# A change to a kernel

A Trainium2 kernel in raw Bass. Each change is traced through the code before it is run; then its result is given, and at the end why.

## The inputs

From the reference program:

~~~python
kernel_name = 'mk_sandwich_d1_jaxref_r8_84cd4a'
~~~

The reference program's inputs, by name, type and shape:

~~~text
L0_attn_x: float32 [8, 512, 128]
L0_attn_norm_g: float32 [128]
L0_attn_norm_b: float32 [128]
L0_attn_Wq: float32 [128, 1024]
L0_attn_Wkv: float32 [128, 2048]
L0_attn_q_scale: float32 [64]
L0_attn_k_scale: float32 [64]
L0_attn_null_kv: float32 [16, 4, 64]
L0_attn_Wout: float32 [1024, 128]
L0_ffn_weight: float32 [128, 128]
L0_ffn_bias: float32 [128]
~~~

## The kernel

This version passes the check below. Parts that the changes do not touch are left out, as marked.

~~~python
from contextlib import ExitStack
import concourse.bass as bass
from concourse import mybir
F32 = mybir.dt.float32
F32R = mybir.dt.float32r
ALU = mybir.AluOpType
ACT = mybir.ActivationFunctionType
AX = mybir.AxisListType
B, N, DIM = 8, 512, 128
H, DH, NNULL = 16, 64, 2
PAIRS = H // 2
TT = N // 128
# ... lines 13 to 22 left out
EPS = 1e-5
# ... lines 24 to 69 left out
class Body:
    def __init__(self, b, first=False, last=False):
        self.b, self.first, self.last = b, first, last
# ... lines 73 to 80 left out
    def _at(self, bank, key):
        if key in self.uses[bank]:
            return self.start[bank] + self.uses[bank].index(key)
        before = self.before[bank]
        return self.start[bank] - (len(before) - before.index((key[0], key[1] + self.shift)))
    def w(self, *key):
        bank = next(i for i, uses in enumerate(self.uses) if key in uses)
# ... lines 88 to 90 left out
    def late(self, u):
        return self.start[1] + sum(len(slot(LATE, s, self.first, self.last)) for s in range(u))
    def n(self, *key):
        return self._at(TURN, key)
    def place(self, table, u):
        return slot(table, u, self.first, self.last)
    def closing(self, u):
        return END_FIRST.get(u, []) if self.first else []
    def ahead(self, v):
        return v < PAIRS or not self.last
    def behind(self, v):
        return v >= 0 or not self.first
    def pair(self, v):
        return self.b * PAIRS + v
class Prologue(Body):
    def __init__(self):
        self.b, self.first, self.last = -1, False, False
# ... lines 108 to 110 left out
class Tail(Body):
    def __init__(self):
        last = Body(B - 1, last=True)
        self.b, self.first, self.last = B - 1, False, True
        self.uses, self.before, self.shift = USES_TAIL, last.uses, 0
        self.start = [s + len(u) for s, u in zip(last.start, last.uses)]
def every_batch(eng, prologue, body, tail):
    prologue(Prologue())
    body(Body(0, first=True))
    with eng.Fori(1, B - 1) as b:
        body(Body(b))
    body(Body(B - 1, last=True))
    tail(Tail())
def wait_apart(eng, sem, value, carrier):
# ... lines 125 to 132 stand in the diff
    maxima = nc.dram_tensor("maxima", (B * PAIRS, 2, N), F32, kind="Internal").ap()
    v_ends = nc.dram_tensor("v_ends", (B, NNULL, H * DH), F32, kind="Internal").ap()
    with ExitStack() as ctx:
        def sb(name, shape, dt=F32):
            return ctx.enter_context(nc.sbuf_tensor(name, shape, dt))
        def split(name, shape):
            return [sb(f"{name}_{part}", shape, F32R) for part in ("hi", "lo")]
        def psum(name, shape):
            return ctx.enter_context(nc.psum_tensor(name, shape, F32))
        def sem(name):
            return ctx.enter_context(nc.semaphore(name))
# ... lines 144 to 149 stand in the diff
        wf_sb, wdT = sb("wf_sb", [128, 128]), sb("wdT", [128, 128])
        bias_sb = sb("bias_sb", [128, DIM])
        g_sb, b_sb = sb("g_sb", [128, 1]), sb("b_sb", [128, 1])
        qs_sb, ks_sb, qk_scale = sb("qs_sb", [128, 1]), sb("ks_sb", [128, 1]), sb("qk_scale", [128, 1])
        null_k, null_sq = sb("null_k", [128, PAIRS, NNULL]), sb("null_sq", [128, PAIRS, NNULL])
        null_r = sb("null_r", [128, PAIRS, NNULL])
        null_v = sb("null_v", [128, H * DH])
        x_in = sb("x_in", [128, TT, DIM])
        x1 = sb("x1", [128, TT, DIM])
# ... lines 159 to 172 stand in the diff
        q_hi, q_lo = [[sb(f"q_{part}{s}", [128, N], F32R) for s in range(2)] for part in ("hi", "lo")]
        k_rows = sb("k_rows", [128, PAIRS * KEYS], F32R)
        q_rows = [sb(f"q_rows{s}", [128, N], F32R) for s in range(2)]
        v_sb = sb("v_sb", [128, KT, H * DH])
        r_s = sb("r_s", [128, N])
        sq = sb("sq", [128, 2, N])
        ss, ln_ss, r_tok = sb("ss", [128, 4 * TT]), sb("ln_ss", [128, 4 * TT]), sb("r_tok", [128, 4 * TT])
        qn, kn = [sb(name, [128, TT, 256]) for name in ("qn", "kn")]
        probs_sb = [sb(f"probs{s}", [128, 2, PW]) for s in range(2)]
        probs = [[t[:, h, :] for h in range(2)] for t in probs_sb]
        added = [[sb(f"added{s}{h}", [128, QN[1]]) for h in range(2)] for s in range(2)]
        heads = sb("heads", [128, PAIRS, N])
        w_in = heads[:, 0:6, :].rearrange("p (w a) n -> p w (a n)", w=3)
        y_sb, u_sb, tmp = (sb(n, [128, TT, DIM]) for n in ("y_sb", "u_sb", "tmp"))
        amax, scl, rscl = sb("amax", [128, TT * 4]), sb("scl", [128, TT * 4]), sb("rscl", [128, TT * 4])
        g_x, g_s, g_h, g_y = (sb(n, [128, N]) for n in ("g_x", "g_s", "g_h", "g_y"))
        scale_rows, large = sb("scale_rows", [1, 2 * DH]), sb("large", [1, 1])
        is_large = sb("is_large", [1, 1], mybir.dt.int32)
        def flat(t):
            return t[:].rearrange("p t d -> p (t d)")
        wd_sb, xd, xdT, xnT_f, out_sb = g_y[:, 0:128], g_y[:], flat(u_sb), flat(tmp), g_s
        ps_scores = psum("ps_scores", [128, 4, 512])
# ... lines 195 to 199 left out
        x_loaded, x1_loaded, out_stored = sem("x_loaded"), sem("x1_loaded"), sem("out_stored")
# ... lines 201 to 214 left out
        weighted, headed = sem("weighted"), sem("headed")
        y_summed = sem("y_summed")
        step = sem("step")
        var_ready, rstd_ready, var_ln = sem("var_ready"), sem("rstd_ready"), sem("var_ln")
        fvar_ready, frstd_ready, fvar_ln = sem("fvar_ready"), sem("frstd_ready"), sem("fvar_ln")
        normed = sem("normed")
# ... lines 221 to 230 stand in the diff
        pool_waited, dve_waited = sem("pool_waited"), sem("dve_waited")
        scales_in, found, large_found = sem("scales_in"), sem("found"), sem("large_found")
        s_dist_in, s_loaded, s_step = sem("s_dist_in"), sem("s_loaded"), sem("s_step")
        s_var, s_rstd, s_turn, s_turned = sem("s_var"), sem("s_rstd"), sem("s_turn"), sem("s_turned")
        s_features, s_projected = sem("s_features"), sem("s_projected")
# ... lines 236 to 238 left out
        s_x, s_xT, s_xnT = x1, flat(u_sb), flat(y_sb)
        s_wq, s_wk = g_x[:, 0:128], g_x[:, 128:256]
        s_q, s_k = probs[0][0][:, 0:N], probs[0][1][:, 0:N + NNULL]
        s_qr, s_kr = probs[1][0][:, 0:N], probs[1][1][:, 0:N + NNULL]
        s_dist, s_biased = v_sb[:, 0, 0:DIST], v_sb[:, 1, 0:N + NNULL]
        s_slopes, s_max, s_neg = amax[:, 0:2], scl[:, 0:2 * TT], rscl[:, 0:2 * TT]
        S_LOADS = 8
        S_ROUNDS = B * PAIRS
        S_STEPS = 31
        def each_pair(eng, one):
            with eng.Fori(0, B) as b:
# ... lines 250 to 258 left out
        HALF = [slice(0, DH), slice(DH, 128)]
        BIAS = [slice(0, PAD + 1), slice(DH, DH + PAD + 1)]
        block = ctx.enter_context(nc.Block())
        @block.sync
        def _(sp):
# ... lines 264 to 267 left out
            for i, t in enumerate((q_scale, k_scale)):
                sp.dma_start(scale_rows[:, DH * i:DH * i + DH], t.rearrange("(a n) -> a n", a=1)).then_inc(scales_in, 16)
            sp.dma_start(x_in[:], one(x_t, 0)).then_inc(x_loaded, 16)
# ... lines 271 to 279 left out
            for b in range(B):
                sp.dma_start(x_ends[NNULL * b:NNULL * b + NNULL, :], x[b, N - NNULL:N, :]).then_inc(ends_in, 16)
            sp.dma_start(w_in[:, 2, :], wkv[:, 1024:2048]).then_inc(weights_in[2], 16)
            sp.dma_start(wf_sb[:], weight).then_inc(late_in, 16)
            sp.dma_start(bias_sb[:], bias.partition_broadcast(128)).then_inc(late_in, 16)
# ... lines 285 to 288 left out
            def search():
                nulls = null_kv.rearrange("h c (d a) -> h c d a", a=1)
                sp.dma_start(s_dist, c_dist).then_inc(s_dist_in, 16)
                def one_pair(b, u, i):
# ... lines 293 to 295 left out
                    for half in range(2):
                        for n in range(NNULL):
                            src = nulls[bass.ds(u * 2 + half, 1), 2 * n].rearrange("h d a -> (h d) a")
# ... lines 299 to 302 left out
                    for half in range(2):
                        sp.dma_start(maxima[bass.ds(i, 1), half].rearrange("a (t p) -> p (a t)", p=128),
                                     s_neg[:, TT * half:TT * half + TT], allow_slow_non_contiguous=True).then_inc(s_stored, 16)
# ... lines 306 to 308 left out
            def store(b):
                sp.dma_start(one(out_t, b), out_sb[:].rearrange("p (t d) -> p t d", d=DIM)).then_inc(out_stored, 16)
            def store_ends(c, k):
                n, bank = c.w("e", k)
                sp.wait_ge(work_evacuated[bank], n + 1)
                cols = slice(512 * k, 512 * k + 512)
                sp.dma_start(v_ends.rearrange("b n d -> (b n) d")[:, cols], v_sb[0:ENDS, KT - 1, cols]) \
                    .then_inc(v_ends_out[k], 16)
            def load_ends(c, b, k):
                sp.wait_ge(weighted, c.pair(0) + 4 if k == 0 else c.pair(0))
                sp.wait_ge(v_ends_out[k], 16)
                cols = slice(512 * k, 512 * k + 512)
                sp.dma_start(v_sb[0:NNULL, KT - 1, cols], v_ends[bass.ds(b, 1), :, cols].rearrange("b n d -> (b n) d")) \
                    .then_inc(v_ends_in[k], 16)
            def load_x1(b):
                sp.dma_start(x1[:], one(x_t, b)).then_inc(x1_loaded, 16)
            def prologue(c):
                load_x1(0)
            def body(c):
                if not c.first:
                    load_ends(c, c.b, 1)
                if not c.last:
                    sp.wait_ge(normed, c.b * 2 + 1)
                    sp.dma_start(x_in[:], one(x_t, c.b + 1)).then_inc(x_loaded, 16)
# ... lines 333 to 340 left out
            def tail(c):
                for k in range(2):
                    sp.wait_ge(out_ready, B + k)
                    sp.dma_start(out_t[B - 1, :, 2 * k:2 * k + 2, :],
                                 out_sb[:, 256 * k:256 * k + 256].rearrange("p (t d) -> p t d", d=DIM)).then_inc(out_stored, 16)
                sp.wait_ge(out_stored, 16 * (B + 1))
# ... lines 347 to 352 stand in the diff
                    pool.dma_start(null_k[HALF[half], :, n], null4[0, half, n], allow_slow_non_contiguous=True) \
                        .then_inc(null_in, 16)
            pool.memset(null_v[:], 0.0).then_inc(cleared, 1)
            for t in [t[:] for t in xlnT]:
                pool.memset(t[:, 0:NNULL].bitcast(F32), 0.0)
# ... lines 358 to 360 left out
            for s, loaded in enumerate((rows_in, rows_late)):
                pairs = slice(0, 2) if s == 0 else slice(2, PAIRS)
# ... lines 363 to 366 left out
            def mask(c, u, j):
                for half in range(2):
# ... lines 369 to 373 left out
                    for kt in CHUNKS[j]:
                        if kt > 0:
                            width = min(128, QN[kt])
                            tk = p[:, PCOL[kt]:PCOL[kt] + width]
                            last = pool.affine_select(out=tk, in_=tk, compare_op=ALU.is_ge, fill=0.0,
                                                      base=0, pattern=[[1, width]], channel_multiplier=-1)
                    if j == 1:
                        last.then_inc(masked_early, 1)
                    if j == NC - 1:
                        last.then_inc(masked, 1)
            def add_first(c, u):
                if c.behind(u - 2):
                    pool.wait_ge(work_filled[TURN], c.n("sum", u - 2) + 1)
                for half in range(2):
                    p, a = probs[u % 2][half], added[u % 2][half]
                    pool.wait_ge(masked_early, c.pair(u) * 2 + half + 1)
                    pool.tensor_tensor(a[:], p[:, Q0[1]:N], p[:, PCOL[1]:PCOL[1] + QN[1]], ALU.add).then_inc(adding, 1)
            def add_rest(c, u):
                for half in range(2):
                    p, a = probs[u % 2][half], added[u % 2][half]
                    pool.wait_ge(masked, c.pair(u) * 2 + half + 1)
                    for kt in range(2, KT):
                        at = Q0[kt] - Q0[1]
                        pool.wait_ge(adding, c.pair(u) * 6 + half * 2 + kt)
# ... lines 398 to 404 left out
            def set_rows(c, v):
                if not isinstance(c, Prologue):
                    wait_apart(pool, scored, (c.pair(v) - 1) * 2 * NC, pool_waited)
                with pool.If(large_flag > 0):
                    for half in range(2):
                        row = DH * half + MAX_ROW
                        pool.dma_start(q_rows[v % 2][row:row + 1, :], maxima[bass.ds(c.pair(v), 1), half]).then_inc(max_in, 16)
                    wait_apart(pool, max_in, c.pair(v) * 32 + 32, pool_waited)
# ... lines 413 to 430 left out
        def _(act):
            act.preload_act_table_set("natural_log_exp_and_others")
            def search():
                def one_pair(b, u, i):
                    for k in range(2):
                        act.wait_ge(s_var, i * 2 + k + 1)
                        act.activation(lnv[:], var[:], ACT.Ln).then_inc(s_ln, 1)
                        act.wait_ge(s_ln, i * 3 + k + 1)
                        act.activation(rstd[:], lnv[:], ACT.Exp, scale=-0.5).then_inc(s_rstd, 1)
# ... lines 440 to 442 left out
                    act.activation(s_kr[:, 0:NNULL], ps_work[:, 0, 0:NNULL], ACT.Ln).then_inc(s_ln, 1)
                    act.wait_ge(s_ln, i * 3 + 3)
                    act.activation(s_qr, s_qr, ACT.Exp, scale=-0.5)
                    act.activation(s_kr, s_kr, ACT.Exp, scale=-0.5).then_inc(s_roots, 1)
                each_pair(act, one_pair)
            if_large(act, search)
            def exps(c, u, j):
# ... lines 450 to 454 left out
                act.activation(probs_sb[v % 2][:, :, p0:p0 + CW[j]], ps_scores[:, k % 4:k % 4 + 2, 0:CW[j]], ACT.Exp) \
                    .then_inc(exped, 2)
            def squares(c, u):
                if isinstance(c, Prologue) and u > 5:
                    act.wait_ge(early_filled, u - 5)
                    act.wait_ge(reduced, u - 5)
                    src = ps_scores[:, 2 * (u - 6):2 * (u - 6) + 2, :]
                else:
                    act.wait_ge(work_filled[0], c.tok(u) + 1)
                    src = ps_work[:, 0:2, :]
                act.activation(sq[:], src, ACT.Square).then_inc(squared, 1)
            def roots(c, u):
                act.wait_ge(reduced, c.pair(u) + 4)
                act.activation(ln_ss[:], ss[:], ACT.Ln).then_inc(ss_ln, 1)
                act.wait_ge(ss_ln, c.pair(u) + 4)
                act.activation(r_tok[:], ln_ss[:], ACT.Exp, scale=-0.5).then_inc(rooted, 1)
            def root_sum(c, v):
                n = c.n("sum", v)
                act.wait_ge(work_filled[TURN], n + 1)
                act.activation(r_s[:], ps_work[:, TURN, :], ACT.Ln).then_inc(work_evacuated[TURN], 1)
                act.wait_ge(work_evacuated[TURN], n + 1)
                act.activation(r_s[:], r_s[:], ACT.Exp, scale=-1.0).then_inc(root_ready, 1)
            def high_q(c, v):
                n, bank = c.w("qT", v)
                act.wait_ge(work_filled[bank], n + 1)
                if not isinstance(c, Prologue):
                    act.wait_ge(scored, (c.pair(v) - 1) * 2 * NC)
                act.activation(q_hi[v % 2][:], ps_work[:, bank, :], ACT.Copy, scale=qk_scale[:, 0:1]).then_inc(q_high, 1)
            def high_k(c, v):
                n, bank = c.w("kT", v)
# ... lines 485 to 492 stand in the diff
                n, bank = c.w("xT", k)
                act.wait_ge(work_filled[bank], n + 1)
                if k == 0:
                    act.activation(xlnT[0][:, NNULL:NNULL + N], ps_work[:, bank, :], ACT.Copy).then_inc(x_high[0], 1)
                else:
                    act.activation(xnT_f, ps_work[:, bank, :], ACT.Identity, bias=b_sb[:, 0:1], scale=g_sb[:, 0:1]) \
                        .then_inc(work_evacuated[bank], 1)
                    act.wait_ge(work_evacuated[bank], n + 1)
                    act.activation(xnT[0][:], xnT_f, ACT.Copy).then_inc(x_high[1], 1)
            def evacuate_work(c, uses):
                for what, t in uses:
                    if what == "xT":
                        high_x(c, t)
                    if on_scalar(what, t):
                        n, bank = c.w(what, t)
                        cols = slice(512, 1024) if what == "v1" else slice(0, 512)
                        act.wait_ge(work_filled[bank], n + 1)
                        if what == "e":
                            act.wait_ge(v_ends_cleared, 1)
                            act.activation(v_sb[0:ENDS, KT - 1, 512 * t:512 * t + 512], ps_work[0:ENDS, bank, :], ACT.Copy) \
                                .then_inc(work_evacuated[bank], 1)
                            continue
                        act.activation(v_sb[:, t, cols], ps_work[:, bank, :], ACT.Copy).then_inc(work_evacuated[bank], 1)
            def split_weights(k, parts):
# ... lines 517 to 531 stand in the diff
                high_k(c, PAIRS)
                act.wait_ge(null_ready, 2)
                act.activation(null_r[:], null_sq[:], ACT.Ln).then_inc(null_ln, 1)
                act.wait_ge(null_ln, 1)
                act.activation(null_r[:], null_r[:], ACT.Exp, scale=-0.5).then_inc(null_r_ready, 1)
                roots(c, 6)
# ... lines 538 to 544 left out
                act.activation(endsT[0][:], ps_heads[:, AT_ENDS], ACT.Copy).then_inc(ends_high, 1)
                act.wait_ge(late_in, 16 * N_LATE)
            def body(c):
                for u in STEPS:
# ... lines 549 to 552 left out
                    if c.ahead(group_of(u)[1]):
                        squares(c, u)
                    exps(c, u, 0)
                    if c.ahead(u + 2):
                        high_k(c, u + 2)
# ... lines 558 to 564 stand in the diff
                    if c.behind(u - 1):
                        root_sum(c, u - 1)
                    evacuate_work(c, c.place(MIDDLE, u))
# ... lines 568 to 583 stand in the diff
            def search():
                def one_pair(b, u, i):
                    pe.wait_ge(s_turn, i + 1)
                    for k, src in enumerate((xln, xn)):
                        for t in range(TT):
                            mm = pe.transpose(ps_work[:, k, 128 * t:128 * t + 128], src[:, t, :], ident[:])
# ... lines 590 to 595 left out
                    pe.matmul(ps_heads[:], ones2[:], s_kr[:, NNULL:NNULL + N], start=True, stop=True)
                    pe.matmul(ps_work[:, 0, 0:NNULL], ones2[:], s_kr[:, 0:NNULL], start=True, stop=True).then_inc(s_summed, 1)
                    pe.wait_ge(s_operands, i + 1)
                    for half in range(2):
                        for t in range(TT):
                            n = half * TT + t
                            if n > 1:
                                pe.wait_ge(s_read, i * 2 * TT + n - 1)
                            q = s_q[HALF[half], 128 * t:128 * t + 128]
                            at = 2 * (n % 2)
                            pe.matmul(ps_scores[:, at, :], q, s_k[HALF[half], 0:N], start=True, stop=True)
                            pe.matmul(ps_scores[:, at + 1, 0:NNULL], q, s_k[HALF[half], N:N + NNULL],
# ... lines 608 to 623 left out
            def project(c, u):
                what, v = group_of(u)
                weights, src, lead = (w_q, xnT, 0) if what == "q" else (w_k, xlnT, NNULL)
                cols = slice(128 * (v % PAIRS), 128 * (v % PAIRS) + 256)
# ... lines 628 to 633 left out
                dst = ps_scores[:, 2 * (u - 6):2 * (u - 6) + 2, :] if early else ps_work[:, 0:2, :]
# ... lines 635 to 639 left out
            def turn(c, what, v):
                src, col = (qn if what == "qT" else kn), 128 * (v % 2)
# ... lines 642 to 647 left out
            def scores(c, u, j):
# ... lines 649 to 651 left out
                if j == 0:
# ... lines 653 to 655 left out
                    pe.wait_ge(rows_set, c.pair(u) + 1)
# ... lines 657 to 659 left out
                for kt in CHUNKS[j]:
                    at_keys = u * KEYS + 128 * kt
                    end = min(128 * kt + 128, KEYS)
                    tiles = [k_hi[:, u, 128 * kt:end], k_lo[:, u, 128 * kt:end],
# ... lines 664 to 673 left out
            def weigh(c, u):
# ... lines 675 to 680 left out
                if c.behind(u - 1):
                    pe.wait_ge(headed, k)
# ... lines 683 to 689 left out
            def sums(c, u):
                o = use_work(c, "sum", u)
                pe.wait_ge(summed, c.pair(u) * 2 + 2)
                for half in range(2):
                    pe.matmul(o[HALF[half], 0:Q0[1]], ones, probs[u % 2][half][:, 0:Q0[1]], start=True, stop=True)
                for half in range(2):
                    mm = pe.matmul(o[HALF[half], Q0[1]:], ones, added[u % 2][half][:], start=True, stop=True)
                mm.then_inc(work_filled[TURN], 1)
# ... lines 698 to 711 left out
            def turn_x(c, b, k):
                src = (xln, xn)[k]
# ... lines 714 to 723 left out
            def project_out(c, k):
                pe.wait_ge(headed, c.pair(0))
# ... lines 726 to 740 left out
            def prologue(c):
# ... lines 742 to 750 left out
                pe.transpose(ps_heads[:, AT_ENDS], x_ends[:], ident[0:ENDS, 0:ENDS]).then_inc(ends_turned, 1)
# ... lines 752 to 758 left out
            def fill(c, uses):
                for what, t in uses:
# ... lines 761 to 766 left out
                    if what == "yl":
                        o = use_work(c, "yl", t)
                        pe.wait_ge(headed, c.pair(PAIRS - 2))
# ... lines 770 to 780 left out
            def body(c):
                for u in STEPS:
# ... lines 783 to 794 left out
                    if c.last and u == PAIRS - 1:
# ... lines 796 to 798 left out
                    if c.behind(u - 1):
                        sums(c, u - 1)
# ... lines 801 to 806 left out
                        pe.wait_ge(work_evacuated[0], c.tok(u) + 1)
                    fill(c, c.place(LATE, u))
                    fill(c, c.closing(u))
                    if not (c.last and u == PAIRS - 1):
                        scores(c, u, 2)
# ... lines 812 to 819 stand in the diff
                        for i in range(2):
                            mm = add_out(ps_work[:, k, 128 * i:128 * i + 128], 2 * k + i, [v], True)
                        if v == PAIRS - 1:
                            mm.then_inc(y_summed, 1)
                pe.wait_ge(exped, B * PAIRS * 2 * NC)
                f = (ps_heads, ps_scores[:, 3, :])
# ... lines 826 to 829 left out
                pe.wait_ge(step, DVE_STEPS_PRO + DVE_STEPS_FIRST + (B - 2) * DVE_STEPS_LOOP + DVE_STEPS_SCALED)
                for i in range(12):
                    pe.matmul(ps_scores[:, 2, 0:128], ident[:], bias_sb[:], start=True, stop=True)
                for k in range(2):
                    pe.wait_ge(xd_ready, B + k)
                    for i in range(2):
                        at = 256 * k + 128 * i
                        mm = pe.transpose(ps_scores[:, k, 128 * i:128 * i + 128], xd[:, at:at + 128], ident[:])
                    mm.then_inc(xd_turned, 1)
                for k in range(2):
                    pe.wait_ge(xd_copied, k + 1)
                    for i in range(2):
                        at = 256 * k + 128 * i
                        mm = pe.matmul(f[k][:, 128 * i:128 * i + 128], xdT[:, at:at + 128], wdT[:], start=False, stop=(i == 1))
                    mm.then_inc(f_summed, 1)
            every_batch(pe, prologue, body, tail)
        @block.vector
        def _(dve):
            own = Steps(dve, step, dve_waited)
            stepped, settle = own.stepped, own.settle
# ... lines 850 to 854 left out
            dve.tensor_tensor(scale_rows[:, 0:DH], scale_rows[:, 0:DH], scale_rows[:, DH:2 * DH], ALU.mult).then_inc(found, 1)
# ... lines 856 to 859 left out
            def search():
# ... lines 861 to 864 left out
                def one_pair(b, u, i):
                    sown.start(i * S_STEPS)
                    dve.wait_ge(s_loaded, i * (16 * S_LOADS) + 16 * S_LOADS)
                    for k, (src, dst) in enumerate(((s_x, xln), (xln, xn))):
# ... lines 869 to 872 left out
                        dve.tensor_scalar(var[:], mv[:, :, 1], EPS, None, ALU.add).then_inc(s_var, 1)
                        dve.wait_ge(s_rstd, i * 2 + k + 1)
                        for t in range(TT):
                            ins_ = dve.tensor_scalar(dst[:, t, :], src[:, t, :], mv[:, t, 0:1], rstd[:, t:t + 1],
                                                     ALU.subtract, ALU.mult)
# ... lines 878 to 883 left out
                    dve.tensor_scalar(s_xnT, ps_work[:, 1, :], g_sb[:, 0:1], b_sb[:, 0:1], ALU.mult, ALU.add) \
# ... lines 885 to 887 left out
                    sdo(dve.tensor_copy(s_k[:, NNULL:NNULL + N], ps_work[:, 1, :]))
                    sdo(dve.tensor_tensor(s_qr, s_q, s_q, ALU.mult))
                    dve.tensor_tensor(s_kr, s_k, s_k, ALU.mult).then_inc(s_squares, 1)
                    dve.wait_ge(s_roots, i + 1)
                    sdo(dve.scalar_tensor_tensor(s_q, s_qr, 1e12, s_q, ALU.min, ALU.mult))
                    sdo(dve.tensor_scalar(s_q, s_q, qk_scale[:, 0:1], None, ALU.mult))
                    dve.scalar_tensor_tensor(s_k, s_kr, 1e12, s_k, ALU.min, ALU.mult).then_inc(s_operands, 1)
                    dve.wait_ge(s_dist_in, 16)
                    for half in range(2):
                        for t in range(TT):
                            n = half * TT + t
                            dve.wait_ge(s_scored, i * 2 * TT + n + 1)
                            at = 2 * (n % 2)
                            raw = ps_scores[:, at:at + 2, :].rearrange("p a n -> p (a n)")[:, 0:N + NNULL]
                            dist = s_dist[:, 384 - 128 * t:384 - 128 * t + N + NNULL]
                            dve.scalar_tensor_tensor(s_biased, dist, s_slopes[:, half:half + 1], raw,
                                                     ALU.mult, ALU.add).then_inc(s_read, 1)
                            dve.wait_ge(s_read, i * 2 * TT + n + 1)
                            sdo(dve.tensor_reduce(s_max[:, n:n + 1], s_biased, AX.X, ALU.max))
                    dve.tensor_scalar(s_neg, s_max, -1.0, None, ALU.mult).then_inc(s_maxima, 1)
# ... lines 908 to 910 left out
                dve.tensor_tensor(qk_scale[:], qs_sb[:], ks_sb[:], ALU.mult).then_inc(found, 1)
                dve.wait_ge(found, 3)
                dve.tensor_scalar(qk_scale[:], qk_scale[:], SCALE, None, ALU.mult).then_inc(found, 1)
                dve.wait_ge(found, 4)
                each_pair(dve, one_pair)
# ... lines 916 to 931 stand in the diff
                                             ALU.subtract, ALU.mult)
# ... lines 933 to 951 stand in the diff
                    .then_inc(ends_normed, 1)
            def ends_split():
                dve.wait_ge(ends_high, 1)
                dve.tensor_tensor(endsT[1][:], ps_heads[:, AT_ENDS], endsT[0][:], ALU.subtract).then_inc(ends_low, 1)
            def prep_xn(b):
                dve.wait_ge(rstd_ready, b * 2 + 2)
                standardise(xn, xln, mv, rstd).then_inc(normed, 1)
            def evacuate_x(c, k):
                mid = slice(NNULL, NNULL + N)
                if k == 0:
                    src = fetch(c, "xT", 0)
                    dve.wait_ge(x_high[0], c.b + 2)
                    dve.tensor_tensor(xlnT[1][:, mid], src, xlnT[0][:, mid], ALU.subtract).then_inc(evacuated(c, "xT", k), 1)
                else:
                    dve.wait_ge(x_high[1], c.b + 2)
                    dve.tensor_tensor(xnT[1][:], xnT_f, xnT[0][:], ALU.subtract).then_inc(xn_split, 1)
            def evacuate_v(c, what, t):
                half = int(what[1])
                cols = slice(512 * half, 512 * half + 512)
                src = fetch(c, what, t)
                if t == 0:
                    ins_ = dve.tensor_tensor(v_sb[:, 0, cols], src, null_v[:, cols], ALU.add)
                else:
                    ins_ = dve.tensor_copy(v_sb[:, t, cols], src)
                ins_.then_inc(evacuated(c, what, t), 1)
            def reduce_squares(c, u):
                dve.wait_ge(squared, c.pair(u) + 4)
                dve.tensor_reduce(ss[:], sq[:].rearrange("p w (g d) -> p (w g) d", d=DH), AX.X, ALU.add).then_inc(reduced, 1)
            def normalise(c, u):
                what, v = group_of(u)
                early = isinstance(c, Prologue) and u > 5
                dve.wait_ge(rooted, c.pair(u) + 4)
                if early:
                    dve.wait_ge(early_filled, u - 5)
                    src = ps_scores[:, 2 * (u - 6):2 * (u - 6) + 2, :]
                else:
                    fetch(c, "tok", u)
                    src = ps_work[:, 0:2, :]
# ... lines 990 to 992 left out
                dst = qn if what == "q" else kn
# ... lines 994 to 997 left out
            def split_k(c, v):
                u = v % PAIRS
                mid = slice(NNULL, NNULL + N)
                src = fetch(c, "kT", v)
                dve.wait_ge(k_high, c.pair(v) + 1)
                dve.tensor_tensor(k_lo[:, u, mid], src, k_hi[:, u, mid], ALU.subtract).then_inc(evacuated(c, "kT", v), 1)
            def split_q(c, v):
                s = v % 2
                src = fetch(c, "qT", v)
                dve.wait_ge(q_high, c.pair(v) + 1)
                dve.scalar_tensor_tensor(q_lo[s][:], src, qk_scale[:, 0:1], q_hi[s][:],
                                         ALU.mult, ALU.subtract).then_inc(evacuated(c, "qT", v), 1)
            def finish_heads(c, u):
                dve.wait_ge(root_ready, c.pair(u) + 1)
                dve.wait_ge(weighted, c.pair(u) + 1)
                dve.tensor_tensor(heads[:, u % PAIRS, :], ps_heads[:, :], r_s[:], ALU.mult).then_inc(headed, 1)
            def quantise_scale(src, width):
                nb = width // 32
                stepped(dve.tensor_reduce(amax[:, 0:nb], blocks(src), AX.X, ALU.max, apply_absolute_value=True))
                settle()
                stepped(dve.tensor_scalar(scl[:, 0:nb], amax[:, 0:nb], 1 / 7.5, 1e-30, ALU.mult, ALU.max))
                settle()
                stepped(dve.reciprocal(rscl[:, 0:nb], scl[:, 0:nb]))
                settle()
                stepped(dve.tensor_tensor(blocks(g_x[:, 0:width]), blocks(src), spread(rscl[:, 0:nb], nb), ALU.mult))
                settle()
            def quantise_step(width):
                exponent, gh = g_h[:, 0:width].bitcast(mybir.dt.int32), g_h[:, 0:width]
                stepped(dve.tensor_scalar(exponent, g_x[:, 0:width].bitcast(mybir.dt.int32), 0x7F800000, None,
                                          ALU.bitwise_and))
                settle()
                stepped(dve.tensor_scalar(gh, gh, 1.0, 1 / 16, ALU.max, ALU.mult))
                settle()
            def quantise_round(width):
                gx, gs, gh, gy = (g[:, 0:width] for g in (g_x, g_s, g_h, g_y))
                stepped(dve.scalar_tensor_tensor(gs, gh, 1.5 * 2 ** 24, gx, ALU.mult, ALU.add))
                settle()
                stepped(dve.scalar_tensor_tensor(gy, gh, -1.5 * 2 ** 24, gs, ALU.mult, ALU.add))
                settle()
                stepped(dve.tensor_tensor(gs, gy, gx, ALU.subtract))
                settle()
            def quantise_ties(width):
                gx, gs, gh, gy = (g[:, 0:width] for g in (g_x, g_s, g_h, g_y))
                stepped(dve.tensor_tensor(gs, gs, gh, ALU.is_equal))
                settle()
                stepped(dve.tensor_tensor(gs, gs, gh, ALU.mult))
                settle()
            def quantise_end(width, done):
                nb = width // 32
                gs, gy = g_s[:, 0:width], g_y[:, 0:width]
                stepped(dve.scalar_tensor_tensor(gy, gs, -2.0, gy, ALU.mult, ALU.add))
                settle()
                dve.tensor_tensor(blocks(gy), blocks(gy), spread(scl[:, 0:nb], nb), ALU.mult).then_inc(done, 1)
# ... lines 1051 to 1053 left out
                return a.rearrange("p (a e) -> p a e", e=1).to_broadcast([128, nb, 32])
            def finish_y(c, k):
                src = fetch(c, "y", k)
                dve.tensor_copy(flat(y_sb)[:, 256 * k:256 * k + 256], src[:, 0:256]).then_inc(evacuated(c, "y", k), 1)
                if k == 1:
# ... lines 1059 to 1065 stand in the diff
            def finish_x1(b):
                dve.wait_ge(x1_loaded, b * 16 + 16)
# ... lines 1068 to 1074 stand in the diff
                settle()
                if not (isinstance(b, int) and b == 0):
                    dve.wait_ge(out_stored, 16 * b)
                quantise_scale(flat(u_sb), N)
            def finish_f(c):
                n, bank = c.w("f", 0)
                dve.tensor_tensor(y_sb[:], fetch(c, "f", 0).rearrange("p (t d) -> p t d", d=DIM),
# ... lines 1082 to 1088 stand in the diff
                settle()
                dve.tensor_tensor(out_sb[:], flat(tmp), flat(x1), ALU.add).then_inc(out_ready, 1)
            def evacuate(c, uses):
                for what, t in uses:
                    if what in ("u0", "v0", "v1") and not on_scalar(what, t):
# ... lines 1094 to 1096 left out
                    if what == "xd":
                        dve.tensor_copy(xdT, fetch(c, "xd", 0)).then_inc(evacuated(c, "xd", 0), 1)
# ... lines 1099 to 1104 left out
            def low_weights(k, parts):
                dve.wait_ge(w_high, k + 1)
                dve.tensor_tensor(parts[1][:], w_in[:, k, :], parts[0][:], ALU.subtract).then_inc(w_low, 1)
            def prologue(c):
# ... lines 1109 to 1120 left out
                dve.tensor_tensor(null_sq[:], null_k[:], null_k[:], ALU.mult).then_inc(null_ready, 1)
                dve.wait_ge(consts_in, 16 * N_CONST)
                stepped(dve.tensor_tensor(qk_scale[:], qs_sb[:], ks_sb[:], ALU.mult))
                settle()
                dve.tensor_scalar(qk_scale[:], qk_scale[:], SCALE, None, ALU.mult).then_inc(qk_scaled, 1)
# ... lines 1126 to 1147 left out
            def body(c):
                own.start(DVE_STEPS_PRO if c.first else (c.b - 1) * DVE_STEPS_LOOP + (DVE_STEPS_PRO + DVE_STEPS_FIRST))
                for u in STEPS:
# ... lines 1151 to 1160 left out
                    if not c.last:
# ... lines 1162 to 1165 left out
                    if not c.first:
                        if u == 2:
                            scale_y(c.b - 1)
                        if u == 3:
                            start_xd(c.b - 1)
                    elif u == 3:
                        quantise_scale(wf_sb[:], 128)
                    width = 128 if c.first else N
# ... lines 1174 to 1185 left out
                    if not c.last and u == 1:
                        prep_xn(c.b + 1)
                if not c.first:
                    finish_out(c.b - 1)
                if c.first:
# ... lines 1191 to 1206 stand in the diff
                quantise_ties(N)
                stepped(dve.scalar_tensor_tensor(g_y[:], g_s[:], -2.0, g_y[:], ALU.mult, ALU.add))
                settle()
                for k in range(2):
                    half = g_y[:, 256 * k:256 * k + 256]
# ... lines 1212 to 1226 stand in the diff
class Steps:
    def __init__(self, eng, sem, carrier):
        self.carrier = carrier
        self.eng, self.sem, self.base, self.k = eng, sem, 0, 0
    def start(self, base):
        self.base, self.k = base, 0
    def stepped(self, ins):
        self.k += 1
        ins.then_inc(self.sem, 1)
    def settle(self, apart=False):
        if apart:
            wait_apart(self.eng, self.sem, self.base + self.k, self.carrier)
        else:
            self.eng.wait_ge(self.sem, self.base + self.k)
# ... lines 1241 to 1244 left out
def _constants():
# ... lines 1246 to 1252 left out
    keys = np.arange(N + NNULL)
    query = np.arange(N)[None, :] + NNULL
    krows = np.zeros((2, PAD + 1, PAIRS, N + NNULL), np.float32)
    qrows = np.zeros((PAD + 1, N), np.float32)
    krows[:, MAX_ROW, :, :] = 1.0
    for kt in range(KT):
        for n, part in enumerate(parts):
# ... lines 1260 to 1298 left out
~~~

## The check

Each version is built for the chip and then run in the instruction-level simulator with its race detector on. The run must end, and the outputs must be finite and agree with the reference within bounds. A version can fail by a data race, a semaphore race, a deadlock, NaN or inf, wrong values, a read of memory that it has not written, or a refusal by the build. The simulator fills memory that was never written with NaN and refuses most reads of bytes that still belong to an earlier tile.

## Change 1, to the kernel above

~~~diff
--- before.py
+++ after.py
@@ -125,8 +125,8 @@
     eng.wait_ge(sem, value)
     if not isinstance(value, int):
         eng.sem_inc(carrier, 1)
-DVE_STEPS_PRO, DVE_STEPS_FIRST, DVE_STEPS_LOOP = 20, 28, 56
-DVE_STEPS_SCALED = 63
+DVE_STEPS_PRO, DVE_STEPS_FIRST, DVE_STEPS_LOOP = 12, 20, 36
+DVE_STEPS_SCALED = 45
 def layer(nc, ins, out):
     (x, norm_g, norm_b, wq, wkv, q_scale, k_scale, null_kv, wout, weight, bias,
      c_ident, c_ones2, c_krows, c_qrows, c_dist, c_slopes) = ins
@@ -144,6 +144,7 @@
         ident = sb("ident", [128, 128])
         ones2 = sb("ones2", [128, 128])
         ones_sb = sb("ones", [128, 128])
+        eps_sb = sb("eps", [128, 1])
         ones = ones_sb[:, 0:DH]
         w_q, w_k, w_v = (split(n, [128, H * DH]) for n in ("w_q", "w_k", "w_v"))
         wout_sb = sb("wout_sb", [128, PAIRS, DIM])
@@ -159,14 +160,14 @@
         stats, mv = sb("stats", [128, TT, 6]), sb("mv", [128, TT, 2])
         var, lnv, rstd = sb("var", [128, TT]), sb("lnv", [128, TT]), sb("rstd", [128, TT])
         fstats, fmv = sb("fstats", [128, TT, 6]), sb("fmv", [128, TT, 2])
-        fvar, flnv, frstd = sb("fvar", [128, TT]), sb("flnv", [128, TT]), sb("frstd", [128, TT])
+        flnv, frstd = sb("flnv", [128, TT]), sb("frstd", [128, TT])
         xln, xn = sb("xln", [128, TT, DIM]), sb("xn", [128, TT, DIM])
         xlnT = split("xlnT", [128, KEYS])
         ENDS = B * NNULL
         AT_ENDS = slice(128, 128 + ENDS)
         x_ends = sb("x_ends", [ENDS, DIM])
         end_stats, end_mv = sb("end_stats", [ENDS, 6]), sb("end_mv", [ENDS, 2])
-        end_var, end_ln, end_rstd = (sb(n, [ENDS, 1]) for n in ("end_var", "end_ln", "end_rstd"))
+        end_ln, end_rstd = (sb(n, [ENDS, 1]) for n in ("end_ln", "end_rstd"))
         endsT = split("endsT", [128, ENDS])
         xnT = split("xnT", [128, N])
         k_hi, k_lo = split("k", [128, PAIRS, KEYS])
@@ -221,10 +222,11 @@
         xd_ready, out_ready = sem("xd_ready"), sem("out_ready")
         null_in, null_ln, null_r_ready = sem("null_in"), sem("null_ln"), sem("null_r_ready")
         xd_turned, xd_copied, f_summed = sem("xd_turned"), sem("xd_copied"), sem("f_summed")
+        eps_set, tiles_centred, tiles_scaled = sem("eps_set"), sem("tiles_centred"), sem("tiles_scaled")
         wd_ready, null_ready = sem("wd_ready"), sem("null_ready")
         qk_scaled = sem("qk_scaled")
         ends_in, ends_var, ends_logged, ends_rooted = sem("ends_in"), sem("ends_var"), sem("ends_logged"), sem("ends_rooted")
-        ends_stats, ends_mean = sem("ends_stats"), sem("ends_mean")
+        ends_stats = sem("ends_stats")
         ends_normed, ends_turned, ends_high, ends_low = sem("ends_normed"), sem("ends_turned"), sem("ends_high"), sem("ends_low")
         v_ends_cleared, v_ends_out = sem("v_ends_cleared"), [sem(f"v_ends_out{k}") for k in range(2)]
         v_ends_in = [sem(f"v_ends_in{k}") for k in range(2)]
@@ -347,6 +349,7 @@
             every_batch(sp, prologue, body, tail)
         @block.gpsimd
         def _(pool):
+            pool.memset(eps_sb[:], EPS).then_inc(eps_set, 1)
             null4 = null_kv.rearrange("(u a) (n c) d -> c a n d u", a=2, c=2)
             for half in range(2):
                 for n in range(NNULL):
@@ -485,8 +488,8 @@
                 act.wait_ge(work_filled[bank], n + 1)
                 act.activation(k_hi[:, v % PAIRS, NNULL:NNULL + N], ps_work[:, bank, :], ACT.Copy).then_inc(k_high, 1)
             def rstd_of(ready, k, v, ln, ln_done, dst, done):
-                act.wait_ge(ready, k + 1)
-                act.activation(ln[:], v[:], ACT.Ln).then_inc(ln_done, 1)
+                act.wait_ge(ready, (k + 1) * TT)
+                act.activation(ln[:], v[:, :, 1], ACT.Ln, bias=eps_sb[:, 0:1]).then_inc(ln_done, 1)
                 act.wait_ge(ln_done, k + 1)
                 act.activation(dst[:], ln[:], ACT.Exp, scale=-0.5).then_inc(done, 1)
             def high_x(c, k):
@@ -517,15 +520,18 @@
                 act.wait_ge(weights_in[k], 16)
                 act.activation(parts[0][:], w_in[:, k, :], ACT.Copy).then_inc(w_high, 1)
             def prologue(c):
-                rstd_of(var_ready, 0, var, lnv, var_ln, rstd, rstd_ready)
-                rstd_of(var_ready, 1, var, lnv, var_ln, rstd, rstd_ready)
+                rstd_of(var_ready, 0, mv, lnv, var_ln, rstd, rstd_ready)
+                rstd_of(var_ready, 1, mv, lnv, var_ln, rstd, rstd_ready)
                 split_weights(0, w_k)
                 act.wait_ge(cleared, 2)
                 high_x(c, 0)
                 act.wait_ge(consts_in, 16 * N_CONST)
                 high_x(c, 1)
                 split_weights(1, w_q)
-                rstd_of(ends_var, 0, end_var, end_ln, ends_logged, end_rstd, ends_rooted)
+                act.wait_ge(ends_var, 1)
+                act.activation(end_ln[:], end_mv[:, 1:2], ACT.Ln, bias=eps_sb[0:ENDS, 0:1]).then_inc(ends_logged, 1)
+                act.wait_ge(ends_logged, 1)
+                act.activation(end_rstd[:], end_ln[:], ACT.Exp, scale=-0.5).then_inc(ends_rooted, 1)
                 squares(c, 5)
                 roots(c, 5)
                 squares(c, 6)
@@ -558,7 +564,7 @@
                     if c.ahead(group_of(u)[1]):
                         roots(c, u)
                     if u in (2, 3, 7) and not c.first:
-                        rstd_of(fvar_ready, (c.b - 1) * 3 + (2, 3, 7).index(u), fvar, flnv, fvar_ln, frstd, frstd_ready)
+                        rstd_of(fvar_ready, (c.b - 1) * 3 + (2, 3, 7).index(u), fmv, flnv, fvar_ln, frstd, frstd_ready)
                     exps(c, u, 1)
                     if c.last and u == PAIRS - 1:
                         exps(c, u, 2)
@@ -568,16 +574,22 @@
                     evacuate_work(c, c.place(LATE, u))
                     evacuate_work(c, c.closing(u))
                     if u in (0, 1) and not c.last:
-                        rstd_of(var_ready, (c.b + 1) * 2 + u, var, lnv, var_ln, rstd, rstd_ready)
+                        rstd_of(var_ready, (c.b + 1) * 2 + u, mv, lnv, var_ln, rstd, rstd_ready)
+            def scale_half(k, dst):
+                act.wait_ge(tiles_centred, 2 * k + 2)
+                act.wait_ge(frstd_ready, (B - 1) * 3 + k + 1)
+                for t in (2, 3):
+                    act.activation(dst[:, t, :], dst[:, t, :], ACT.Copy, scale=frstd[:, t:t + 1]).then_inc(tiles_scaled, 1)
             def tail(c):
                 root_sum(c, PAIRS - 1)
-                for k in range(2):
-                    rstd_of(fvar_ready, (B - 1) * 3 + k, fvar, flnv, fvar_ln, frstd, frstd_ready)
+                for k, dst in enumerate((tmp, u_sb)):
+                    rstd_of(fvar_ready, (B - 1) * 3 + k, fmv, flnv, fvar_ln, frstd, frstd_ready)
+                    scale_half(k, dst)
                 for k in range(2):
                     act.wait_ge(xd_turned, k + 1)
-                    act.activation(xdT[:, 256 * k:256 * k + 256], ps_scores[:, k, 0:256], ACT.Copy) \
-                        .then_inc(xd_copied, 1)
-                rstd_of(fvar_ready, (B - 1) * 3 + 2, fvar, flnv, fvar_ln, frstd, frstd_ready)
+                    act.activation(xdT[:, 256 * k:256 * k + 256], ps_scores[:, k, 0:256], ACT.Copy).then_inc(xd_copied, 1)
+                rstd_of(fvar_ready, (B - 1) * 3 + 2, fmv, flnv, fvar_ln, frstd, frstd_ready)
+                scale_half(2, tmp)
             every_batch(act, prologue, body, tail)
         @block.tensor
         def _(pe):
@@ -812,8 +824,8 @@
                 if c.first:
                     pe.wait_ge(wout_in, 16)
             def tail(c):
+                sums(c, PAIRS - 1)
                 weigh(c, PAIRS - 1)
-                sums(c, PAIRS - 1)
                 for v in (PAIRS - 2, PAIRS - 1):
                     pe.wait_ge(headed, c.pair(v) + 1)
                     for k in range(2):
@@ -916,16 +928,14 @@
             if_large(dve, search)
             def evacuated(c, *key):
                 return work_evacuated[c.w(*key)[1]]
-            def layer_stats(src, st, agg, v, ready, filled_tiles=None):
+            def layer_stats(src, st, agg, ready, filled_tiles=None):
                 for t in range(TT):
                     if filled_tiles is not None:
                         dve.wait_ge(filled_tiles, t // 2 + 1)
                     stepped(dve.bn_stats(st[:, t, :], src(t)))
                 settle(apart=True)
                 for t in range(TT):
-                    stepped(dve.bn_aggr(agg[:, t, :], st[:, t, :]))
-                settle()
-                dve.tensor_scalar(v[:], agg[:, :, 1], EPS, None, ALU.add).then_inc(ready, 1)
+                    dve.bn_aggr(agg[:, t, :], st[:, t, :]).then_inc(ready, 1)
             def standardise(dst, src, agg, r, by_tile=False):
                 for t in range(TT):
                     last = dve.tensor_scalar(dst[:, t, :], src(t) if by_tile else src[:, t, :], agg[:, t, 0:1], r[:, t:t + 1],
@@ -933,19 +943,17 @@
                 return last
             def prep_stats(b):
                 dve.wait_ge(x_loaded, b * 16 + 16)
-                layer_stats(lambda t: x_in[:, t, :], stats, mv, var, var_ready)
+                layer_stats(lambda t: x_in[:, t, :], stats, mv, var_ready)
             def prep_xln(b):
                 dve.wait_ge(rstd_ready, b * 2 + 1)
                 standardise(xln, x_in, mv, rstd).then_inc(normed, 1)
                 dve.wait_ge(normed, b * 2 + 1)
-                layer_stats(lambda t: xln[:, t, :], stats, mv, var, var_ready)
+                layer_stats(lambda t: xln[:, t, :], stats, mv, var_ready)
             def ends_statistics():
                 dve.wait_ge(ends_in, 16 * B)
                 dve.bn_stats(end_stats[:], x_ends[:]).then_inc(ends_stats, 1)
                 dve.wait_ge(ends_stats, 1)
-                dve.bn_aggr(end_mv[:], end_stats[:]).then_inc(ends_mean, 1)
-                dve.wait_ge(ends_mean, 1)
-                dve.tensor_scalar(end_var[:], end_mv[:, 1:2], EPS, None, ALU.add).then_inc(ends_var, 1)
+                dve.bn_aggr(end_mv[:], end_stats[:]).then_inc(ends_var, 1)
             def ends_scale():
                 dve.wait_ge(ends_rooted, 1)
                 dve.tensor_scalar(x_ends[:], x_ends[:], end_mv[:, 0:1], end_rstd[:, 0:1], ALU.subtract, ALU.mult) \
@@ -1059,7 +1067,7 @@
                     for i in range(2):
                         n, bank = c.w("y", i)
                         dve.wait_ge(work_evacuated[bank], n + 1)
-                    layer_stats(lambda t: y_sb[:, t, :], fstats, fmv, fvar, fvar_ready)
+                    layer_stats(lambda t: y_sb[:, t, :], fstats, fmv, fvar_ready)
             def scale_y(b, y=lambda t: y_sb[:, t, :]):
                 dve.wait_ge(frstd_ready, b * 3 + 1)
                 stepped(standardise(tmp, y, fmv, frstd, True))
@@ -1068,7 +1076,7 @@
                 settle()
                 stepped(dve.tensor_tensor(x1[:], tmp[:], x1[:], ALU.add))
                 settle()
-                layer_stats(lambda t: x1[:, t, :], fstats, fmv, fvar, fvar_ready)
+                layer_stats(lambda t: x1[:, t, :], fstats, fmv, fvar_ready)
             def start_xd(b):
                 dve.wait_ge(frstd_ready, b * 3 + 2)
                 stepped(standardise(u_sb, x1, fmv, frstd))
@@ -1082,7 +1090,7 @@
                                   bias_sb[:].rearrange("p (a d) -> p a d", a=1).to_broadcast([128, TT, DIM]),
                                   ALU.add).then_inc(work_evacuated[bank], 1)
                 dve.wait_ge(work_evacuated[bank], n + 1)
-                layer_stats(lambda t: y_sb[:, t, :], fstats, fmv, fvar, fvar_ready)
+                layer_stats(lambda t: y_sb[:, t, :], fstats, fmv, fvar_ready)
             def finish_out(b):
                 dve.wait_ge(frstd_ready, b * 3 + 3)
                 stepped(standardise(tmp, y_sb, fmv, frstd))
@@ -1191,16 +1199,30 @@
                     own.check(DVE_STEPS_FIRST)
                 elif not c.last:
                     own.check(DVE_STEPS_LOOP)
+            def scale_halves(k, dst, src):
+                for t in (2, 3):
+                    dve.tensor_scalar(dst[:, t, :], src(t), fmv[:, t, 0:1], None, ALU.subtract).then_inc(tiles_centred, 1)
+                dve.wait_ge(frstd_ready, (B - 1) * 3 + k + 1)
+                for t in (0, 1):
+                    stepped(dve.tensor_scalar(dst[:, t, :], src(t), fmv[:, t, 0:1], frstd[:, t:t + 1],
+                                              ALU.subtract, ALU.mult))
             def tail(c):
                 finish_heads(c, PAIRS - 2)
                 finish_heads(c, PAIRS - 1)
                 def tiles_of(banks):
                     return lambda t: banks[t // 2][:, 128 * (t % 2):128 * (t % 2) + 128]
                 y = tiles_of((ps_work[:, 0, :], ps_work[:, 1, :]))
-                layer_stats(y, fstats, fmv, fvar, fvar_ready, y_summed)
-                scale_y(B - 1, y)
+                layer_stats(y, fstats, fmv, fvar_ready, y_summed)
+                dve.wait_ge(fvar_ready, ((B - 1) * 3 + 1) * TT)
+                scale_halves(0, tmp, y)
+                dve.wait_ge(tiles_scaled, 2)
                 finish_x1(B - 1)
-                start_xd(B - 1)
+                dve.wait_ge(fvar_ready, ((B - 1) * 3 + 2) * TT)
+                scale_halves(1, u_sb, lambda t: x1[:, t, :])
+                dve.wait_ge(tiles_scaled, 4)
+                settle()
+                dve.wait_ge(out_stored, 16 * (B - 1))
+                quantise_scale(flat(u_sb), N)
                 assert own.k == DVE_STEPS_SCALED, own.k
                 quantise_step(N)
                 quantise_round(N)
@@ -1212,15 +1234,14 @@
                     dve.tensor_tensor(blocks(half), blocks(half), spread(scl[:, 8 * k:8 * k + 8], 8), ALU.mult) \
                         .then_inc(xd_ready, 1)
                 f = tiles_of((ps_heads, ps_scores[:, 3, :]))
-                layer_stats(f, fstats, fmv, fvar, fvar_ready, f_summed)
-                dve.wait_ge(frstd_ready, (B - 1) * 3 + 3)
+                layer_stats(f, fstats, fmv, fvar_ready, f_summed)
+                dve.wait_ge(fvar_ready, ((B - 1) * 3 + 3) * TT)
+                scale_halves(2, tmp, f)
+                settle()
                 for k in range(2):
-                    tiles, cols = slice(2 * k, 2 * k + 2), slice(256 * k, 256 * k + 256)
-                    for t in (2 * k, 2 * k + 1):
-                        last = dve.tensor_scalar(tmp[:, t, :], f(t), fmv[:, t, 0:1], frstd[:, t:t + 1],
-                                                 ALU.subtract, ALU.mult)
-                    stepped(last)
-                    settle()
+                    cols = slice(256 * k, 256 * k + 256)
+                    if k == 1:
+                        dve.wait_ge(tiles_scaled, 6)
                     dve.tensor_tensor(out_sb[:, cols], flat(tmp)[:, cols], flat(x1)[:, cols], ALU.add).then_inc(out_ready, 1)
             every_batch(dve, prologue, body, tail)
     return nc
~~~

### Trace

1. Hunks in order.
   - Step constants go from 20/28/56/63 to 12/20/36/45.
   - `eps_sb` [128,1] is added; `fvar` and `end_var` are removed.
   - Semaphores `eps_set`, `tiles_centred` and `tiles_scaled` are added; `ends_mean` is removed.
   - gpsimd gains `pool.memset(eps_sb[:], EPS).then_inc(eps_set, 1)`.
   - `rstd_of` waits for `(k + 1) * TT` and reads `v[:, :, 1]` with bias `eps_sb`.
   - The prologue, the ends Ln/Exp pair and the body calls now pass `mv`, `fmv` or `end_mv`.
   - `scale_half` is added on scalar, and its tail is rewritten.
   - The tensor tail swaps `sums` and `weigh`.
   - `layer_stats` drops the add of EPS and puts the `ready` increment on each `bn_aggr`.
   - Vector gains `scale_halves`, and its tail stages are rewritten.

2. Are the step constants right? `layer_stats` now makes 4 steps, not 8.
   - Prologue: two calls, 20-8=12.
   - First body: two calls plus a weight quantisation of 4+2+3+2+1=12, so 8+12=20.
   - Loop body: five calls plus 16 other steps, so 20+16=36.
   - Last body: three calls plus 16, so 28. Tail up to the assert: 4 (y statistics), 2 (first halves), 1+4 (`finish_x1`), 2 (second halves) and 4 (`quantise_scale`) make 17. The sum is 45.
   
   The assert holds, and the tensor wait built from these constants matches.

3. Do the `ready` counts agree? `var_ready` rises by 4 per call. Call 0 reaches 4 against the wait for (0+1)*4, call 1 reaches 8, and the last fvar call, k=23, reaches 96 against 24*4. Only vector increments it. `ln_done` stays at k+1. `v[:, :, 1]` is [128,4], the shape of `lnv`. For the ends, one increment meets the wait for 1, and `eps_sb[0:ENDS, 0:1]` is [16,1]. These are legal scalar operands: bias is a per-partition pointer.

4. Does removing the EPS add leave vector reads of the mean unordered? In the bodies, `standardise` follows a wait on `rstd_ready` or `frstd_ready`, which follows the scalar read after all four `bn_aggr`. In the tail, vector waits `fvar_ready` for 22*4, 23*4 and 24*4 before the centring. Ordered.

5. `eps_sb`: who orders its write before its reads? The write is the pool memset, which increments `eps_set`. The reads are in `rstd_of`, first from `rstd_of(var_ready, 0, mv, ...)` in the scalar prologue, and in the ends Ln. Searching every changed line for `eps_set` finds its declaration and this increment only. Omitted lines are common to both versions and cannot wait on a semaphore that did not exist before. The waits before the first read are `act.wait_ge(ready, (k + 1) * TT)`, which vector increments from `bn_aggr` after `x_loaded`, a sync DMA. No pool increment is in that printed chain. `act.wait_ge(cleared, 2)`, which would follow the memset on pool, comes after both prologue `rstd_of` reads. The setup that produces the large flag is partly left out; its printed parts are sync loads of `scale_rows` and vector arithmetic with `found`, neither touching pool. The architecture page of the Trainium skill says engines run in parallel and synchronise only through semaphores. So a pool write and a scalar read of the same bytes have no order between them. In time the memset is pool's first instruction and the first Ln waits for a DMA of microseconds, so the value read is most likely 1e-5; the fault is the missing order, not NaN.

6. `scale_halves` and `scale_half`: stage 0 has vector writing `tmp[:, 2:4]`, with `tiles_centred` reaching 2. Scalar waits for 2, scales in place, and `tiles_scaled` reaches 2. Vector waits for 2 before `finish_x1`, whose settle covers tiles 0 and 1. Stage 1 repeats this on `u_sb` with 4 and 4. Stage 2 uses 6 and 6: `tmp` is rewritten only after the first-stage scalar writes were waited for. The first output half waits by `settle()`, the second also by `tiles_scaled` 6. The PSUM tiles y and f are read by vector alone here. Scalar waits `frstd_ready` for its own Exp. The old xdT contents in `u_sb` were consumed before the batch B-2 result was fetched. No cycle: vector centres before it waits for the roots. Closed.

7. The swap on tensor: what did the old order protect? `weigh(c, 7)` contains `if c.behind(u - 1): pe.wait_ge(headed, k)`. The definition of k is left out; with u=7 it fits `c.pair(7)`=63, the head product of pair 62. `sums(c, 7)` used to follow it and raise `work_filled[TURN]`, which releases `root_sum(c, 7)`. That function writes `r_s` with only the wait `work_filled[TURN] >= n + 1`. The reader of the old `r_s` is `finish_heads(c, PAIRS - 2)`, run in the vector tail.

8. After the swap, does another line order that read before the write? `sums(c, 7)` waits `use_work` and `summed` >= 128. The last visible earlier use of TURN is sum 6, evacuated by scalar. `summed` comes from pool, after masks of exps already issued in the body. The first vector increment after the read in `finish_heads(6)` is `headed` = 63; the printed waits for it are in `weigh(7)`, now later, and the v loop, later still. `yl` waits for `c.pair(6)`=62, one too few. `finish_heads(6)` stands behind `finish_out(B - 2)` on vector, so scalar may overwrite `r_s` first. This is a second unordered pair, resting on pool's omitted lines not waiting for `headed`.

9. Can the swap deadlock? `sums(7)` needs pool's adds, which need probs 7, whose scores were issued in the last body. None of the printed waits needs `weigh(7)`. It does not hang.

10. Weighing: counts, shapes and handovers of the split scaling hold. Two orderings are missing: `eps_sb` (pool write against scalar read, since nothing waits `eps_set`) at the first statistic, and `r_s` (vector read against scalar write) in the tail. The first is met earliest and on every schedule, because it needs no timing to be unordered. The forecast is a data race, reported on `eps_sb` first; values would probably have been right for that buffer.

Verdict before the run: it fails with a data race (chance of passing: 4 in 100).

### Result

The version failed with a data race.

~~~text
RaceCondition: Single-core race (core 0)
READ(eps) without proper synchronization with prior op WRITE(eps) which is Pool instruction #5, but this READ is only synchronized with Pool instructions through #4.
Prior Instruction I-232 :  PL Memset out=[dt.float32@eps_set:[[1, 128], [1, 1]]] mode=Const constant=925353388  update:S[eps_set]++1
Current Instruction I-1857 : ACT Activation wait:S[var_ready]>=4 out=[dt.float32@lnv_set:[[4, 128], [1, 4]]] in=[dt.float32@mv_set+1:[[8, 128], [2, 4]], dt.float32@eps_set:[[1, 128], [1, 1]], 1, 0] func=ActivationFunctionType.Ln  update:S[var_ln]++1
~~~

## Trying a fix

Step 5 found it: `Memset` I-232 is Pool instruction #5 and raises `eps_set`; I-1857, the first `Ln`, waits only for `var_ready` 4, leaving Pool ordered through #4. One scalar wait covers all `eps_sb` reads. Step 8's `r_s` overwrite needs `headed` 63 before `root_sum`.

~~~diff
--- before.py
+++ after.py
@@ -521,4 +521,5 @@
                 act.activation(parts[0][:], w_in[:, k, :], ACT.Copy).then_inc(w_high, 1)
             def prologue(c):
+                act.wait_ge(eps_set, 1)
                 rstd_of(var_ready, 0, mv, lnv, var_ln, rstd, rstd_ready)
                 rstd_of(var_ready, 1, mv, lnv, var_ln, rstd, rstd_ready)
@@ -582,4 +583,5 @@
                     act.activation(dst[:, t, :], dst[:, t, :], ACT.Copy, scale=frstd[:, t:t + 1]).then_inc(tiles_scaled, 1)
             def tail(c):
+                act.wait_ge(headed, c.pair(PAIRS - 1))
                 root_sum(c, PAIRS - 1)
                 for k, dst in enumerate((tmp, u_sb)):
~~~

`eps_set` reaches 1 once and is waited for before every scalar read. `headed` reaches 63 after `finish_heads(c, PAIRS - 2)` reads `r_s`; increment 64 needs the new `root_ready`, so it follows the wait. Neither wait closes a printed cycle, and the swap stays. The remaining risk is a hidden fault in the split tail scaling or in lines left out, which weighs little. Chance of passing: 84 in 100.

The patched version passed the check.

The run confirms that the scalar wait on `eps_set` orders the reported pair; the patched version was not run on a chip. Both waits only add order, and the swap of `sums` and `weigh` stays. The `headed` wait gives up any overlap of the tail's `root_sum` with `finish_heads(c, PAIRS - 2)`. No run tested it alone, and its need rests on step 8's left-out lines, so it is not proven.

## Why change 1 failed

The deciding rule, from the architecture page of the Trainium skill, is that engines run in parallel and synchronise only through semaphores. An increment that nobody waits for orders nothing.

Before the change there was no such buffer: vector added EPS itself with `tensor_scalar`, and scalar read the result after a wait on vector.

A chip has the same missing order, so harm is possible, although the memset is issued early and would likely land first (not run).

The trace in hindsight. Step 5 decided it, with the same buffer, engines and missing wait as the message. One phrase there is false by the message's count: "the memset is pool's first instruction". It is first in the printed Pool block, but the message numbers it Pool instruction #5.

The step counts recount: 12, 20, 36 and 45, and 24*4=96.

Steps 7 and 8 named a second pair on `r_s`. The patched version orders it with `act.wait_ge(headed, c.pair(PAIRS - 1))`, a wait for 63, before the tail's `root_sum`. That this pair was a race before is likely; the message stops at `eps`, and no run had one wait without the other. Those steps rested on left-out lines: the value of `k` in `weigh`, and Pool's lines.

To carry over. When a new buffer is filled by one engine and read by another, search for a semaphore wait that puts the fill before the first read: on the fill's own semaphore, or on a later increment that is itself ordered after the fill. When two tensor stages are swapped, check which wait in the later one had also ordered the earlier one's consumers.
